# A change to a kernel

A Trainium2 kernel in raw Bass. Each change is traced through the code before it is run; then its result is given, and at the end why.

## The inputs

From the reference program:

~~~python
kernel_name = 'mk_adj_preln_d1_adj_256_a331c0'
_drawn_inputs = setup_inputs
def setup_inputs(seed: int = 0):
    np.random.seed(seed)
    _w = jnp.asarray
    def _rec_inputs():
        import jax
        import jax.numpy as jnp
        _gk = jax.random.key(seed)
        x = -0.0005146 + 1 * jax.random.normal(jax.random.fold_in(_gk, 1), (8, 2048, 256), jnp.float32)
        _w = (1.0 + jnp.arange(2048, dtype=jnp.float32)) ** -0.5
        _w = _w / _w.mean()
        _pij = jnp.clip(0.00195312 * _w[:, None] * _w[None, :], 0.0, 1.0)
        _a = jax.random.uniform(jax.random.fold_in(_gk, 2), (8, 2048, 2048)) < _pij
        adj = _a.astype(jnp.int32)
        return x, adj
    x, adj = _rec_inputs()
    def _L0_gnn_setup():
        import jax, jax.numpy as jnp
        import numpy as np
        B, N, C, OUT, S = (4, 2048, 256, 256, 25)
        DENSITY = 0.008
        key = jax.random.key(seed)
        kA, kX, kW = jax.random.split(key, 3)
        A = jax.random.bernoulli(kA, DENSITY, (B, N, N)).astype(jnp.int32)
        X = jax.random.normal(kX, (B, N, C), dtype=jnp.float32)
        W = jax.random.normal(kW, (2 * C, OUT), dtype=jnp.float32) * np.float32(1.0 / np.sqrt(2 * C))
        b = jnp.zeros((OUT,), dtype=jnp.float32)
        return {'A': A, 'X': X, 'W': W, 'b': b}
    _L0_gnn_all = _L0_gnn_setup()
    _L0_gnn_in = {k: v for k, v in _L0_gnn_all.items() if k in ('W', 'b', )}
    del _L0_gnn_all
    return {
        "x": x,
        "adj": adj,
        "L0_gnn_W": _L0_gnn_in["W"],
        "L0_gnn_b": _L0_gnn_in["b"],
    }
def setup_inputs(seed=0):
    import zlib
    import numpy as np
    out = dict(_drawn_inputs(seed))
    spreads = {'L0_gnn_b': (0.0, 0.1)}
    factors = {}
    for name, (base, spread) in spreads.items():
        noise = np.random.default_rng([zlib.crc32(name.encode()), seed]).standard_normal(out[name].shape)
        drawn = base * np.exp(spread * noise) if base else spread * noise
        out[name] = jnp.asarray(drawn.astype(out[name].dtype))
    for name, factor in factors.items():
        out[name] = (out[name] * factor).astype(out[name].dtype)
    return out
~~~

## The kernel

This version passes the check below. Parts that the changes do not touch are left out, as marked.

~~~python
from contextlib import ExitStack
import concourse.bass as bass
from concourse import mybir
ALU = mybir.AluOpType
ACT = mybir.ActivationFunctionType
F32 = mybir.dt.float32
BF16 = mybir.dt.bfloat16
I32 = mybir.dt.int32
U32 = mybir.dt.uint32
I16 = mybir.dt.int16
U16 = mybir.dt.uint16
I8 = mybir.dt.int8
U8 = mybir.dt.uint8
AX_X = mybir.AxisListType.X
P = 128
S = 25
LIGHT = 8
GROUP = 16
QT = 4
RING_A, RING_B = 8, 2
SINGLE = 8
RING_ADJ, RING_AGG = 3, 3
SKIP = 1 << 20
CREDIT = 32
EPS = 1e-5
def value(batch, per_batch, more):
    return batch * per_batch + more
def due(level):
    return not isinstance(level, int) or level > 0
def user_before(n, ring, per_batch):
# ... lines 31 to 40 left out
def build(nc, x, adj, w, b, out):
    B, N, C = x.shape
    OUT = w.shape[1]
    NT = N // P
    NQ = NT // QT
    NG = N // GROUP
    WORDS = N // 32
    KC = 2 * C // P
    NV = S + 1
    NSLOT = S - 1
    NGRP = (NSLOT - SINGLE) // 4
    COLS = 2 * LIGHT + 2
    HG = 32
    assert NT == 16 and NG == P and C == OUT == 256 and KC == 4
    x_rows = x.rearrange("b (t p) c -> b p t c", p=P)
    out_rows = out.rearrange("b (t p) c -> b p t c", p=P)
    adj_rows = adj.rearrange("b (t p) j -> b t p j", p=P)
    h_dram = [nc.dram_tensor(f"h_table{i}", [N, C], F32).ap() for i in range(2)]
    agg_dram = [nc.dram_tensor(f"agg_table{i}", [N, C], F32).ap() for i in range(2)]
    bits_dram = nc.dram_tensor("bits_table", [N, WORDS], U32).ap()
# ... lines 61 to 63 left out
    with ExitStack() as ctx:
        def sb(name, shape, dt):
            return ctx.enter_context(nc.sbuf_tensor(name, shape, dt))
        def ps(name, shape):
            return ctx.enter_context(nc.psum_tensor(name, shape, F32))
        def sem(name):
            return ctx.enter_context(nc.semaphore(name))
        ident = sb("ident", [P, P], F32)
        before = sb("before", [P, P], BF16)
# ... lines 73 to 87 left out
        tile_no = sb("tile_no", [P, NT], F32)
        xs = sb("xs", [P, 2, NT, C], F32)
        adj_in = sb("adj_in", [P, RING_ADJ, N], I32)
        signs = sb("signs", [P, 2, QT, N], I8)
        work_a = sb("work_a", [P, QT * N // 8], U32)
        work_b = sb("work_b", [P, QT * N // 8], U32)
# ... lines 94 to 146 left out
        const_dve = sem("const_dve")
        x_landed = [sem(f"x_landed{i}") for i in range(NQ)]
        adj_landed = [sem(f"adj_landed{i}") for i in range(RING_ADJ)]
        signed = sem("signed")
        pack_step = sem("pack_step")
        signs_used = sem("signs_used")
        bits_packed = sem("bits_packed")
        bits_stored = sem("bits_stored")
# ... lines 155 to 169 left out
        idx_ready = sem("idx_ready")
        bufs_zeroed = sem("bufs_zeroed")
        agg_zeroed = sem("agg_zeroed")
        gathered_first = sem("gathered_first")
        gathered = [sem(f"gathered{i}") for i in range(RING_A)]
        slot_maxed = sem("slot_maxed")
        group_step = sem("group_step")
        rest_maxed = sem("rest_maxed")
        scattered = [sem(f"scattered{i}") for i in range(NQ)]
        agg_landed = [sem(f"agg_landed{i}") for i in range(NQ)]
        h_ready = sem("h_ready")
        turned = sem("turned")
        joined = sem("joined")
        y_ready = sem("y_ready")
        y_copied = sem("y_copied")
        y_added = sem("y_added")
        out_stored = [sem(f"out_stored{i}") for i in range(NQ)]
        passed_pool, passed_dve, passed_act, passed_pe = [sem(f"passed_{e}") for e in ("pool", "dve", "act", "pe")]
        block = ctx.enter_context(nc.Block())
        @block.sync
        def _(sp):
            sp.dma_start(w_sb[:, :, :], w.rearrange("(k p) n -> p k n", p=P)).then_inc(const_landed, 16)
            sp.dma_start(b_sb[:, :], b.rearrange("(a n) -> a n", a=1)).then_inc(const_landed, 16)
            def load_x(nb, par):
                for q in range(NQ):
                    if due(level := value(nb, 16, -16)):
                        sp.wait_ge(out_stored[q], level)
                    sp.dma_start(xs[:, par, q * QT:(q + 1) * QT, :],
                                 x_rows[nb, :, q * QT:(q + 1) * QT, :]).then_inc(x_landed[q], 16)
            def load_adj(nb, t0, t1):
                for t in range(t0, t1):
                    if due(level := value(nb, NT, user_before(t, RING_ADJ, NT) + 1)):
                        sp.wait_ge(signed, level)
                    sp.dma_start(adj_in[:, t % RING_ADJ, :], adj_rows[nb, t]).then_inc(adj_landed[t % RING_ADJ], 16)
            def iteration(i, par, with_next=True):
                load_adj(i + 1, 8, NT)
                if with_next:
                    load_adj(i + 2, 0, RING_ADJ)
                load_x(i + 1, 1 - par)
                if with_next:
                    load_adj(i + 2, RING_ADJ, 8)
            load_adj(0, 0, 8)
            iteration(-1, 1)
            iteration(0, 0)
            with sp.Fori(0, B // 2 - 2) as pair:
                iteration(pair * 2 + 1, 1)
                iteration(pair * 2 + 2, 0)
            iteration(B - 3, 1)
            iteration(B - 2, 0, with_next=False)
            sp.wait_ge(bits_stored, B * 16)
            for s in out_stored:
                sp.wait_ge(s, B * 16)
            for s in h_stored:
                sp.wait_ge(s, B * 16 * NQ)
            for s in scattered:
                sp.wait_ge(s, B * 16 * QT)
        @block.gpsimd
        def _(pool):
            g = nc.gpsimd
            g.iota(iota_i[:, :], pattern=[[1, P]], base=0, channel_multiplier=0).then_inc(const_pool, 1)
            g.iota(position[:, :], pattern=[[1, N]], base=0, channel_multiplier=0).then_inc(const_pool, 1)
            g.iota(row_in_tile[:, :], pattern=[[0, 1]], base=0, channel_multiplier=1,
                   allow_small_or_imprecise_dtypes=True).then_inc(const_pool, 1)
            g.memset(ident[:, :], 0.0).then_inc(const_pool, 1)
            g.memset(before[:, :], 0.0).then_inc(const_pool, 1)
            pool.wait_ge(const_pool, 5)
            g.affine_select(out=ident[:, :], in_=ident[:, :], compare_op=ALU.not_equal, fill=1.0, base=0,
# ... lines 237 to 239 left out
            def gather(dst, par, column, s):
                pool.indirect_dma_start(dst, None, h_dram[par], bass.IndirectOffsetOnAxis(ap=column, axis=0),
                                        bounds_check=N - 1, oob_is_err=False).then_inc(s, 16)
            def past_two(n, one):
# ... lines 244 to 258 left out
            def heavy(i, par):
# ... lines 260 to 264 left out
                with pool.If(n > 0):
                    for t in range(NT):
                        with pool.If(n > t // 2):
                            pool.indirect_dma_start(
                                heavy_bits[:, t, :], None, bits_dram,
                                bass.IndirectOffsetOnAxis(ap=perm[:, par, t:t + 1], axis=0),
                                bounds_check=N - 1, oob_is_err=False).then_inc(heavy_landed, 16)
                    pool.sem_inc(passed_pool, 1)
            def scatter(b_, par):
# ... lines 274 to 277 left out
                for t in range(NT):
                    pool.indirect_dma_start(
                        agg_dram[par], bass.IndirectOffsetOnAxis(ap=perm[:, par, t:t + 1], axis=0),
                        agg[:, t, :], None, bounds_check=N - 1, oob_is_err=False,
                    ).then_inc(scattered[t // QT], 16)
            def first_slot(i, par):
                n = pool.value_load(n_tiles[0:1, par, S - 1:S], min_val=0, max_val=NT)
                def one(t):
                    if t % QT == 0:
                        pool.wait_ge(agg_zeroed, value(i, NQ, t // QT + 1))
                        pool.sem_inc(passed_pool, 1)
                    gather(agg[:, t, :], par, idx[:, par, 0, t:t + 1], gathered_first)
# ... lines 290 to 296 left out
            def one_slot(i, par, k):
# ... lines 298 to 302 left out
                with pool.If(n > 0):
# ... lines 304 to 311 left out
                    pool.sem_inc(passed_pool, 1)
            def four_slots(i, par, g):
                k0 = SINGLE + 1 + 4 * g
                n = pool.value_load(n_tiles[0:1, par, S - 1 - k0:S - k0], min_val=0, max_val=NT)
                def four(t):
                    for k in range(k0, k0 + 4):
                        gather(buf_a[:, (k - 1) % RING_A, t, :], par, idx[:, par, k, t:t + 1],
                               gathered[(k - 1) % RING_A])
                with pool.If(n > 0):
                    pool.wait_ge(slot_maxed, value(i, NSLOT, k0 + 3 - RING_A))
                    pool.sem_inc(passed_pool, 1)
                    four(0)
                    with pool.If(n > 1):
                        four(1)
                    with pool.If(n > 2):
                        for k in range(k0, k0 + 4):
                            if k - RING_B < k0:
                                pool.wait_ge(slot_maxed, value(i, NSLOT, min(k - RING_B, k0 - 1)))
                            else:
                                pool.wait_ge(rest_maxed, pool.snap(rest_done, min_val=0, max_val=60000) + (k - RING_B - k0 + 1))
                            pool.sem_inc(passed_pool, 1)
                            past_two(n, lambda t: gather(buf_b[:, k % RING_B, t - 2, :], par, idx[:, par, k, t:t + 1],
                                                         gathered[(k - 1) % RING_A]))
                        pool.reg_add(rest_done, rest_done, 4)
                    pool.sem_inc(passed_pool, 1)
            def slots(i, par):
                pool.wait_ge(idx_ready, value(i, 1, 1))
                pool.sem_inc(passed_pool, 1)
                for s in h_stored:
                    pool.wait_ge(s, value(i, 16 * NQ, 16 * NQ))
                    pool.sem_inc(passed_pool, 1)
                first_slot(i, par)
# ... lines 344 to 347 left out
                for g4 in range(NGRP):
                    four_slots(i, par, g4)
            def iteration(i, par, with_next=True):
                slots(i, par)
                if with_next:
                    heavy(i + 1, 1 - par)
                scatter(i, par)
            rest_done = pool.alloc_register("rest_done")
            pool.reg_mov(rest_done, 0)
            heavy(0, 0)
            iteration(0, 0)
            with pool.Fori(0, B // 2 - 1) as pair:
                iteration(pair * 2 + 1, 1)
                iteration(pair * 2 + 2, 0)
            iteration(B - 1, 1, with_next=False)
        @block.scalar
        def _(act):
            a = nc.scalar
            act.wait_ge(const_dve, 10)
            act.wait_ge(const_landed, 32)
            def zero_bufs(i):
                if due(level := value(i, NSLOT, 0)):
                    act.wait_ge(slot_maxed, level)
                    act.sem_inc(passed_act, 1)
                zb = zeros[:, :].unsqueeze(1)
                a.activation(buf_a[:, :, :, :].rearrange("p r t c -> p (r t) c"),
                             zb.to_broadcast([P, RING_A * 2, C]), ACT.Copy)
                a.activation(buf_b[:, :, :, :].rearrange("p r t c -> p (r t) c"),
                             zb.to_broadcast([P, RING_B * (NT - 2), C]), ACT.Copy).then_inc(bufs_zeroed, 1)
            def zero_agg(i):
                for q in range(NQ):
                    if due(level := value(i, 16 * QT, 0)):
                        act.wait_ge(scattered[q], level)
                    a.activation(agg[:, q * QT:(q + 1) * QT, :],
                                 zeros[:, :].unsqueeze(1).to_broadcast([P, QT, C]),
                                 ACT.Copy).then_inc(agg_zeroed, 1)
            def sign_quad(nb, q):
                if due(level := value(nb, NQ, q - 1)):
                    act.wait_ge(signs_used, level)
                for t in range(q * QT, (q + 1) * QT):
                    act.wait_ge(adj_landed[t % RING_ADJ],
                                value(nb, 16 * len(range(t % RING_ADJ, NT, RING_ADJ)), 16 * (t // RING_ADJ) + 16))
                    a.activation(
                        signs[:, q % 2, t % QT, :].rearrange("p (w j e) -> p w e j", j=8, e=4),
                        adj_in[:, t % RING_ADJ, :].rearrange("p (w e j) -> p w e j", e=4, j=8),
                        ACT.Sign).then_inc(signed, 1)
            def store_bits(nb):
                act.wait_ge(bits_packed, value(nb, NQ, NQ))
                act.sem_inc(passed_act, 1)
                if due(level := value(nb, 1, 0)):
                    act.wait_ge(idx_ready, level)
                    act.sem_inc(passed_act, 1)
                act.dma_start(bits_rows, bits[:, :, :]).then_inc(bits_stored, 16)
            def norm(nb, par, half):
                t0, t1 = half * NT // 2, (half + 1) * NT // 2
                act.wait_ge(stats_ready, value(nb, 2, half + 1))
                a.activation(std[:, t0:t1], mean_var[:, t0:t1, 1], ACT.Sqrt, bias=eps[:, :]).then_inc(std_ready, 1)
                if due(level := value(nb, NSLOT, -NSLOT)):
                    act.wait_ge(slot_maxed, level)
                    act.sem_inc(passed_act, 1)
                act.wait_ge(norm_ready, value(nb, 2, half + 1))
                act.sem_inc(passed_act, 1)
                for pair_t in range(t0 // 2, t1 // 2):
                    if due(level := value(nb, 16 * NQ, 16 * (pair_t // 2))):
                        act.wait_ge(h_stored[pair_t % 2], level)
                        act.sem_inc(passed_act, 1)
                    for t in range(2 * pair_t, 2 * pair_t + 2):
                        a.activation(h_out[:, pair_t % 2, t % 2, :], xs[:, par, t, :], ACT.Relu,
                                     bias=shift[:, par, t:t + 1], scale=rstd[:, par, t:t + 1]).then_inc(h_written, 1)
                    act.wait_ge(h_written, value(nb, NT, 2 * pair_t + 2))
                    act.sem_inc(passed_act, 1)
                    act.dma_start(h_rows[par][:, 2 * pair_t:2 * pair_t + 2, :],
                                  h_out[:, pair_t % 2, :, :]).then_inc(h_stored[pair_t % 2], 16)
            def load_agg(b_, par, q):
                if q == 0:
                    for s in scattered:
                        act.wait_ge(s, value(b_, 16 * QT, 16 * QT))
                        act.sem_inc(passed_act, 1)
                act.wait_ge(y_added, value(b_, NQ, user_before(q, RING_AGG, NQ) + 1 + CREDIT))
                act.sem_inc(passed_act, 1)
                act.dma_start(agg_in[:, q % RING_AGG, :, :], agg_rows[par][:, q * QT:(q + 1) * QT, :]).then_inc(agg_landed[q], 16)
            def h_again(b_, par, t):
                act.wait_ge(turned, value(b_, NT, t - 1 + CREDIT))
                a.activation(h_tile[:, t % 2, :], xs[:, par, t, :], ACT.Relu, bias=shift[:, par, t:t + 1],
                             scale=rstd[:, par, t:t + 1]).then_inc(h_ready, 1)
            def join(b_, t):
                act.wait_ge(y_ready, value(b_, NT, t - 1 + CREDIT))
                act.wait_ge(turned, value(b_, NT, t + 1 + CREDIT))
                act.sem_inc(passed_act, 1)
                a.activation(joined_t[:, t % 2, :], turned_ps[t % 2][:, :], ACT.Copy).then_inc(joined, 1)
            def relu_y(b_, t):
                act.wait_ge(y_ready, value(b_, NT, t + 1 + CREDIT))
                a.activation(agg_in[:, t // QT % RING_AGG, t % QT, :], y_ps[t % 2][:, :], ACT.Relu).then_inc(y_copied, 1)
            def store_out(b_, par, q):
                act.wait_ge(y_added, value(b_, NQ, q + 1 + CREDIT))
                act.sem_inc(passed_act, 1)
                act.dma_start(out_rows[b_, :, q * QT:(q + 1) * QT, :],
                              xs[:, par, q * QT:(q + 1) * QT, :]).then_inc(out_stored[q], 16)
            def quad_c(b_, par, q):
                if 0 < q < NQ - 1:
                    load_agg(b_, par, q + 1)
                h_again(b_, par, q * QT)
                for t in range(q * QT, (q + 1) * QT):
                    if t + 1 < (q + 1) * QT:
                        h_again(b_, par, t + 1)
                    join(b_, t)
                    if t > q * QT:
                        relu_y(b_, t - 1)
                relu_y(b_, t)
            def iteration(i, par, with_a=True, with_next=True, with_b=True, with_c=True):
                other = 1 - par
                if with_b:
                    zero_agg(i)
                if with_c:
                    load_agg(i - 1, other, 0)
                    load_agg(i - 1, other, 1)
                if with_b:
                    zero_bufs(i)
                if with_c:
                    quad_c(i - 1, other, 0)
                if with_a:
                    sign_quad(i + 1, 2)
                if with_c:
                    quad_c(i - 1, other, 1)
                    store_out(i - 1, other, 0)
                if with_a:
                    sign_quad(i + 1, 3)
                if with_c:
                    quad_c(i - 1, other, 2)
                    store_out(i - 1, other, 1)
                    quad_c(i - 1, other, 3)
                    store_out(i - 1, other, 2)
                if with_a:
                    norm(i + 1, other, 0)
                if with_c:
                    store_out(i - 1, other, 3)
                if with_a:
                    norm(i + 1, other, 1)
                    store_bits(i + 1)
                    if with_next:
                        sign_quad(i + 2, 0)
                        sign_quad(i + 2, 1)
            act.sem_inc(joined, CREDIT)
            act.sem_inc(y_copied, CREDIT)
            sign_quad(0, 0)
            sign_quad(0, 1)
            iteration(-1, 1, with_b=False, with_c=False)
            iteration(0, 0, with_c=False)
            with act.Fori(0, B // 2 - 2) as pair:
                iteration(pair * 2 + 1, 1)
                iteration(pair * 2 + 2, 0)
            iteration(B - 3, 1)
            iteration(B - 2, 0, with_next=False)
            iteration(B - 1, 1, with_a=False)
            iteration(B, 0, with_a=False, with_b=False)
        @block.tensor
        def _(pe):
            pe.wait_ge(const_pool, 7)
            pe.wait_ge(const_dve, 10)
            pe.wait_ge(const_landed, 32)
            def turn(b_, t):
                pe.wait_ge(joined, value(b_, NT, t - 1 + CREDIT))
                pe.wait_ge(h_ready, value(b_, NT, t + 1))
                pe.sem_inc(passed_pe, 1)
                if t % QT == 0:
                    pe.wait_ge(agg_landed[t // QT], value(b_, 16, 16))
                    pe.sem_inc(passed_pe, 1)
                for c in range(KC):
                    src = h_tile[:, t % 2, c * P:(c + 1) * P] if c < 2 else agg_in[:, t // QT % RING_AGG, t % QT, (c - 2) * P:(c - 1) * P]
# ... lines 517 to 527 left out
            def products(b_):
                for q in range(NQ):
                    for t in range(q * QT, (q + 1) * QT):
                        turn(b_, t)
                        if t % QT:
                            multiply(b_, t - 1)
                    multiply(b_, t)
            def rank_rows(nb):
                pe.wait_ge(onehot_ready, value(nb, 1, 1))
                flat = onehot[:, :, :].rearrange("p v t -> p (v t)")
                nc.tensor.matmul(before_ps[:, :], before[:, :], flat, start=True, stop=True)
                nc.tensor.matmul(total_ps[:, :], ones_bf[:, :], flat, start=True, stop=True).then_inc(hist_ready, 1)
                for s in range(NT):
                    pe.wait_ge(select_ready, value(nb, NT, s + 1))
                    for d in range(NT):
                        last = nc.tensor.matmul(
                            ranked_ps[:, d * COLS:(d + 1) * COLS], select[:, s % 2, d * P:(d + 1) * P],
                            carried[:, s, :], start=(s == 0 and d == 0), stop=(s == NT - 1), skip_group_check=True)
                    last.then_inc(carried_step, 1)
            pe.sem_inc(turned, CREDIT)
            pe.sem_inc(y_ready, CREDIT)
            rank_rows(0)
            rank_rows(1)
            with pe.Fori(0, B // 2 - 1) as pair:
                products(pair * 2)
                rank_rows(pair * 2 + 2)
                products(pair * 2 + 1)
                rank_rows(pair * 2 + 3)
            products(B - 2)
            products(B - 1)
        @block.vector
        def _(dve):
# ... lines 560 to 592 left out
            PACK = 7
            def pack_quad(nb, q):
                def step(n):
                    return value(nb, PACK * NQ, PACK * q + n)
                s = signs[:, q % 2, :, :].rearrange("p t n -> p (t n)").bitcast(U32)
                dve.wait_ge(signed, value(nb, NT, (q + 1) * QT))
                v.tensor_scalar(s, s, 0x01010101, None, ALU.bitwise_and).then_inc(pack_step, 1)
                if due(level := value(nb, NQ, q)):
                    dve.wait_ge(found_ready, level)
                    dve.sem_inc(passed_dve, 1)
                dve.wait_ge(pack_step, step(1))
                two = s.rearrange("p (n two) -> p n two", two=2)
                v.scalar_tensor_tensor(half1, two[:, :, 1], 1, two[:, :, 0], ALU.logical_shift_left,
                                       ALU.bitwise_or).then_inc(pack_step, 1)
                dve.wait_ge(pack_step, step(2))
                dve.sem_inc(passed_dve, 1)
                dve.sem_inc(signs_used, 1)
                two = half1.rearrange("p (n two) -> p n two", two=2)
                v.scalar_tensor_tensor(half2, two[:, :, 1], 2, two[:, :, 0], ALU.logical_shift_left,
                                       ALU.bitwise_or).then_inc(pack_step, 1)
                if q == 0:
                    if due(level := value(nb, 16, 0)):
                        dve.wait_ge(bits_stored, level)
                dve.wait_ge(pack_step, step(3))
                dve.sem_inc(passed_dve, 1)
                two = half2.rearrange("p (n two) -> p n two", two=2)
                quad = bits[:, q * QT:(q + 1) * QT, :]
                v.scalar_tensor_tensor(quad.rearrange("p t w -> p (t w)"), two[:, :, 1], 4, two[:, :, 0],
                                       ALU.logical_shift_left, ALU.bitwise_or).then_inc(pack_step, 1)
                dve.wait_ge(pack_step, step(4))
                dve.sem_inc(passed_dve, 1)
                dve.sem_inc(bits_packed, 1)
                v.scalar_tensor_tensor(keys[:, :, :], quad.bitcast(U16), 128.0,
                                       group_no[:, :].unsqueeze(1).to_broadcast([P, QT, NG]),
                                       ALU.mult, ALU.add).then_inc(pack_step, 1)
                dve.wait_ge(pack_step, step(5))
                dve.sem_inc(passed_dve, 1)
                for t in range(QT):
                    ins = v.max(top_groups[:, t, :], keys[:, t, :])
                ins.then_inc(pack_step, 1)
                dve.wait_ge(pack_step, step(6))
                v.tensor_tensor(cand[:, :, :, :].rearrange("p t g i -> p (t g) i"),
                                top_groups[:, :, :].rearrange("p t g -> p (t g)").unsqueeze(2).to_broadcast([P, QT * 8, GROUP]),
                                pick[:, :].unsqueeze(1).to_broadcast([P, QT * 8, GROUP]),
                                ALU.bitwise_and).then_inc(pack_step, 1)
                dve.wait_ge(pack_step, step(7))
                dve.sem_inc(passed_dve, 1)
                for t in range(QT):
                    ins = v.max(found[:, q * QT + t, :], cand[:, t, :, :].rearrange("p g i -> p (g i)"))
                ins.then_inc(found_ready, 1)
            NORM = 6
            def norm_stats(nb, par, half):
                t0, t1 = half * NT // 2, (half + 1) * NT // 2
                for q in range(2 * half, 2 * half + 2):
                    dve.wait_ge(x_landed[q], value(nb, 16, 16))
                    dve.sem_inc(passed_dve, 1)
                for t in range(t0, t1):
                    ins = v.bn_stats(stats[:, t, :], xs[:, par, t, :])
                ins.then_inc(norm_step, 1)
                if due(level := value(nb, 2, half - 1)):
                    dve.wait_ge(std_ready, level)
                    dve.sem_inc(passed_dve, 1)
                dve.wait_ge(norm_step, value(nb, NORM, 3 * half + 1))
                dve.sem_inc(passed_dve, 1)
                for t in range(t0, t1):
                    ins = v.bn_aggr(mean_var[:, t, :], stats[:, t, :])
                ins.then_inc(stats_ready, 1)
            def norm_scale(nb, par, half):
                t0, t1 = half * NT // 2, (half + 1) * NT // 2
                if due(level := value(nb, NT, -NT)):
                    dve.wait_ge(h_ready, level)
                    dve.sem_inc(passed_dve, 1)
                dve.wait_ge(std_ready, value(nb, 2, half + 1))
                v.reciprocal(rstd[:, par, t0:t1], std[:, t0:t1]).then_inc(norm_step, 1)
                dve.wait_ge(norm_step, value(nb, NORM, 3 * half + 2))
                v.scalar_tensor_tensor(shift[:, par, t0:t1], mean_var[:, t0:t1, 0], -1.0, rstd[:, par, t0:t1], ALU.mult,
                                       ALU.mult).then_inc(norm_step, 1)
                dve.wait_ge(norm_step, value(nb, NORM, 3 * half + 3))
                dve.sem_inc(norm_ready, 1)
            RANK = 34
            def count_rows(nb, steps):
                f2 = found[:, :, :].rearrange("p t k -> p (t k)")
                dve.wait_ge(found_ready, value(nb, NQ, NQ))
                dve.sem_inc(passed_dve, 1)
                v.tensor_copy(found_f[:, :], f2).then_inc(found_step, steps.up())
                dve.wait_ge(found_step, steps.now)
                dve.sem_inc(passed_dve, 1)
                v.tensor_scalar(found_f[:, :].bitcast(I32), found_f[:, :].bitcast(I32), 23, None,
                                     ALU.logical_shift_right).then_inc(found_step, steps.up())
                v.tensor_scalar(f2, f2, 127, None, ALU.bitwise_and).then_inc(found_step, steps.up())
                dve.wait_ge(found_step, steps.now)
                dve.sem_inc(passed_dve, 1)
                if due(level := value(nb, NT, 0)):
                    dve.wait_ge(carried_step, level)
                v.tensor_copy(carried[:, :, 0:LIGHT], found[:, :, :]).then_inc(found_step, steps.up())
# ... lines 688 to 700 left out
                dve.sem_inc(passed_dve, 1)
                v.tensor_scalar(pb, pb, 0x3333, None, ALU.bitwise_and).then_inc(found_step, steps.up())
                dve.wait_ge(found_step, steps.now)
                dve.sem_inc(passed_dve, 1)
# ... lines 705 to 707 left out
                v.tensor_scalar(pb, pa, 4, 0x0F0F, ALU.logical_shift_right, ALU.bitwise_and).then_inc(found_step, steps.up())
                v.tensor_scalar(pa, pa, 0x0F0F, None, ALU.bitwise_and).then_inc(found_step, steps.up())
                dve.wait_ge(found_step, steps.now)
                dve.sem_inc(passed_dve, 1)
# ... lines 712 to 726 left out
                dve.sem_inc(passed_dve, 1)
                v.tensor_scalar(count[:, :], count[:, :], float(S), None, ALU.min).then_inc(found_step, steps.up())
                dve.wait_ge(found_step, steps.now)
                dve.sem_inc(passed_dve, 1)
                if due(level := value(nb, 1, 0)):
                    dve.wait_ge(hist_ready, level)
                v.tensor_tensor(onehot[:, :, :], count[:, :].unsqueeze(1).to_broadcast([P, NV, NT]),
                                counts_down[:, :].unsqueeze(2).to_broadcast([P, NV, NT]),
                                ALU.is_equal).then_inc(onehot_ready, 1)
            def rank_rows(nb, steps):
                dve.wait_ge(hist_ready, value(nb, 1, 1))
                v.tensor_tensor_scan(cum[:, :], ones_f[:, :], total_ps[:, :], 0.0, ALU.mult, ALU.add).then_inc(found_step, steps.up())
                dve.wait_ge(found_step, steps.now)
                dve.sem_inc(passed_dve, 1)
                v.tensor_tensor(spot[:, :], cum[:, :], total_ps[:, :], ALU.subtract).then_inc(found_step, steps.up())
                dve.wait_ge(found_step, steps.now)
                dve.sem_inc(passed_dve, 1)
                v.tensor_tensor(spot[:, :], spot[:, :], before_ps[:, :], ALU.add).then_inc(found_step, steps.up())
                dve.wait_ge(found_step, steps.now)
                dve.sem_inc(passed_dve, 1)
                v.tensor_tensor(spot[:, :], spot[:, :], onehot[:, :, :].rearrange("p v t -> p (v t)"), ALU.mult).then_inc(found_step, steps.up())
                dve.wait_ge(found_step, steps.now)
                dve.sem_inc(passed_dve, 1)
                v.tensor_reduce(rank[:, :], spot[:, :].rearrange("p (v t) -> p t v", v=NV), AX_X, ALU.add).then_inc(found_step, steps.up())
                dve.wait_ge(found_step, steps.now)
                dve.sem_inc(passed_dve, 1)
            def select_rows(nb):
                for s in range(NT):
                    if due(level := value(nb, NT, s - 1)):
                        dve.wait_ge(carried_step, level)
                    v.tensor_scalar(select[:, s % 2, :], position[:, :], rank[:, s:s + 1], None,
                                    ALU.is_equal).then_inc(select_ready, 1)
            def index_rows(nb, par, steps):
                for s in scattered:
                    if due(level := value(nb, 16 * QT, -16 * QT)):
                        dve.wait_ge(s, level)
                        dve.sem_inc(passed_dve, 1)
                more_than = cum[:, :].rearrange("p (v t) -> p v t", v=NV)
                v.tensor_scalar(tiles_f[:, 0:S], more_than[:, 0:S, NT - 1], float(P - 1), None,
                                ALU.add).then_inc(found_step, steps.up())
                v.tensor_scalar(tiles_f[:, S:S + 1], more_than[:, S - 1 - LIGHT:S - LIGHT, NT - 1], float(2 * P - 1), None,
                                ALU.add).then_inc(found_step, steps.up())
                dve.wait_ge(found_step, steps.now)
                dve.sem_inc(passed_dve, 1)
                v.tensor_scalar(n_tiles[:, par, 0:S], tiles_f[:, 0:S], 7, None,
                                ALU.logical_shift_right).then_inc(found_step, steps.up())
                v.tensor_scalar(n_tiles[:, par, S:S + 1], tiles_f[:, S:S + 1], 8, None,
                                ALU.logical_shift_right).then_inc(found_step, steps.up())
                dve.wait_ge(carried_step, value(nb, NT, NT))
                v.tensor_copy(ranked[:, :, :].rearrange("p t c -> p (t c)"), ranked_ps[:, :]).then_inc(found_step, steps.up())
                dve.wait_ge(found_step, steps.now)
                dve.sem_inc(passed_dve, 1)
                group, bit1 = ranked[:, :, 0:LIGHT], ranked[:, :, LIGHT:2 * LIGHT]
                so = slot_of[:, :].rearrange("p (t k) -> p t k", k=8)
                no = no_slot[:, :].rearrange("p (t k) -> p t k", k=8)
                v.scalar_tensor_tensor(so, group, float(GROUP), bit1, ALU.mult, ALU.add).then_inc(found_step, steps.up())
                v.tensor_scalar(no, bit1, 0.0, float(SKIP), ALU.is_equal, ALU.mult).then_inc(found_step, steps.up())
                v.scalar_tensor_tensor(row_of[:, :], ranked[:, :, 2 * LIGHT + 1], float(P),
                                            ranked[:, :, 2 * LIGHT], ALU.mult, ALU.add).then_inc(found_step, steps.up())
                dve.wait_ge(found_step, steps.now)
                dve.sem_inc(passed_dve, 1)
                v.scalar_tensor_tensor(idx[:, par, 0:LIGHT, :].rearrange("p k t -> p t k"), so, -1.0, no,
                                            ALU.add, ALU.add).then_inc(found_step, steps.up())
                v.tensor_copy(perm[:, par, :], row_of[:, :]).then_inc(found_step, steps.up())
                dve.wait_ge(found_step, steps.now)
                dve.sem_inc(passed_dve, 1)
                dve.sem_inc(ranked_ready, 1)
                assert steps.n == RANK, steps.n
            HEAVY = 37
# ... lines 796 to 878 left out
            def maxed(lo, hi, k):
                src = buf_a[:, (k - 1) % RING_A, lo:hi, :] if hi <= 2 else buf_b[:, k % RING_B, lo - 2:hi - 2, :]
                dst = agg[:, lo:hi, :]
                return v.tensor_tensor(dst, dst, src, ALU.max)
            def slot(i, par, k):
                n = dve.value_load(n_tiles[0:1, par, S - 1 - k:S - k], min_val=0, max_val=NT)
                if k == 1:
                    n0 = dve.value_load(n_tiles[0:1, par, S - 1:S], min_val=0, max_val=NT)
                    dve.reg_add(total_first, total_first, n0 * 16)
                    dve.wait_ge(agg_zeroed, value(i, NQ, NQ))
                    dve.sem_inc(passed_dve, 1)
                    dve.wait_ge(bufs_zeroed, value(i, 1, 1))
                    dve.sem_inc(passed_dve, 1)
                    with dve.If(n0 > 0):
                        dve.wait_ge(gathered_first, read(total_first))
                        dve.sem_inc(passed_dve, 1)
                total = totals[(k - 1) % RING_A]
                dve.reg_add(total, total, n * 16)
                if due(level := value(i, NSLOT, k - 1)):
                    dve.wait_ge(slot_maxed, level)
                    dve.sem_inc(passed_dve, 1)
                with dve.If(n > 0):
                    dve.wait_ge(gathered[(k - 1) % RING_A], read(total))
                    dve.sem_inc(passed_dve, 1)
                    with dve.If(n > 1):
                        with dve.If(n > 2):
                            with dve.If(n > 4):
                                with dve.If(n > 8):
                                    maxed(8, NT, k)
                                maxed(4, 8, k)
                            maxed(2, 4, k)
                        maxed(1, 2, k)
                    dve.sem_inc(passed_dve, 1)
                maxed(0, 1, k).then_inc(slot_maxed, 1)
            def four_slots(i, par, g4):
                k0 = SINGLE + 1 + 4 * g4
                r = (k0 - 1) % RING_A
                n = dve.value_load(n_tiles[0:1, par, S - 1 - k0:S - k0], min_val=0, max_val=NT)
                dve.wait_ge(slot_maxed, value(i, NSLOT, k0 - 1))
                dve.sem_inc(passed_dve, 1)
                for j in range(4):
                    dve.reg_add(totals[r + j], totals[r + j], n * 16)
                with dve.If(n > 0):
                    with dve.If(n > 2):
                        for j in range(4):
                            dve.wait_ge(gathered[r + j], read(totals[r + j]))
                            dve.sem_inc(passed_dve, 1)
                            with dve.If(n > 4):
                                with dve.If(n > 8):
                                    maxed(8, NT, k0 + j)
                                maxed(4, 8, k0 + j)
                            maxed(2, 4, k0 + j).then_inc(rest_maxed, 1)
                            dve.reg_add(rest_done, rest_done, 1)
                            dve.wait_ge(rest_maxed, read(rest_done))
                            dve.sem_inc(passed_dve, 1)
                    for j in range(4):
                        dve.wait_ge(gathered[r + j], read(totals[r + j]))
                        dve.sem_inc(passed_dve, 1)
                def fold(t):
                    return v.tensor_tensor(buf_a[:, r:r + 2, t, :], buf_a[:, r:r + 2, t, :], buf_a[:, r + 2:r + 4, t, :],
                                           ALU.max)
                with dve.If(n > 1):
                    fold(1)
                fold(0).then_inc(group_step, 1)
                dve.wait_ge(group_step, value(i, 2 * NGRP, 2 * g4 + 1))
                dve.sem_inc(passed_dve, 1)
                with dve.If(n > 1):
                    maxed(1, 2, k0)
                maxed(0, 1, k0).then_inc(group_step, 1)
                dve.wait_ge(group_step, value(i, 2 * NGRP, 2 * g4 + 2))
                dve.sem_inc(passed_dve, 1)
                with dve.If(n > 1):
                    maxed(1, 2, k0 + 1)
                maxed(0, 1, k0 + 1).then_inc(slot_maxed, 4)
            def add_x(b_, par, q):
                dve.wait_ge(y_copied, value(b_, NT, (q + 1) * QT + CREDIT))
                quad = xs[:, par, q * QT:(q + 1) * QT, :]
                v.tensor_tensor(quad, quad, agg_in[:, q % RING_AGG, :, :], ALU.add).then_inc(y_added, 1)
            def iteration(i, par, with_a=True, with_b=True, with_c=True):
                nb, other = i + 1, 1 - par
                steps = Steps(nb * RANK)
                if with_a:
                    pack_quad(nb, 0)
                    pack_quad(nb, 1)
                if with_c:
                    add_x(i - 1, other, 0)
                if with_a:
                    pack_quad(nb, 2)
                if with_b:
                    slot(i, par, 1)
                if with_c:
                    add_x(i - 1, other, 1)
                if with_a:
                    pack_quad(nb, 3)
                if with_b:
                    slot(i, par, 2)
                if with_c:
                    add_x(i - 1, other, 2)
                if with_b:
                    slot(i, par, 3)
                if with_a:
                    norm_stats(nb, other, 0)
                if with_b:
                    slot(i, par, 4)
                if with_a:
                    norm_scale(nb, other, 0)
                if with_c:
                    add_x(i - 1, other, 3)
                if with_b:
                    slot(i, par, 5)
                if with_a:
                    count_rows(nb, steps)
                if with_b:
                    slot(i, par, 6)
                if with_a:
                    norm_stats(nb, other, 1)
                if with_b:
                    slot(i, par, 7)
                if with_a:
                    norm_scale(nb, other, 1)
                if with_b:
                    slot(i, par, 8)
                if with_a:
                    rank_rows(nb, steps)
                if with_b:
                    four_slots(i, par, 0)
                if with_a:
                    select_rows(nb)
                if with_b:
                    four_slots(i, par, 1)
                    four_slots(i, par, 2)
                if with_a:
                    index_rows(nb, other, steps)
                if with_b:
                    four_slots(i, par, 3)
                if with_a:
                    heavy_rows(nb, other)
            iteration(-1, 1, with_b=False, with_c=False)
            iteration(0, 0, with_c=False)
            with dve.Fori(0, B // 2 - 1) as pair:
                iteration(pair * 2 + 1, 1)
                iteration(pair * 2 + 2, 0)
            iteration(B - 1, 1, with_a=False)
            iteration(B, 0, with_a=False, with_b=False)
_INS = ["x", "adj", "L0_gnn_W", "L0_gnn_b"]
def kernel(**inputs):
    import numpy as _np
    import concourse.bacc as _bacc
    from concourse import mybir as _mybir
    from concourse.bass_utils import run_bass_kernel_spmd as _run
    nc = _bacc.Bacc("TRN2", target_bir_lowering=False, num_devices=1)
    arrays, args = {}, []
    for name in _INS:
        a = _np.ascontiguousarray(inputs[name])
        arrays[f"in_{name}_dram"] = a
        args.append(nc.dram_tensor(f"in_{name}_dram", a.shape, _mybir.dt.from_np(a.dtype), kind="ExternalInput").ap())
    shape = tuple(inputs["x"].shape)
    args.append(nc.dram_tensor("out_dram", shape, _mybir.dt.float32, kind="ExternalOutput").ap())
# ... lines 1037 to 1040 left out
~~~

## The check

Each version is built for the chip and then run in the instruction-level simulator with its race detector on. The run must end, and the outputs must be finite and agree with the reference within bounds. A version can fail by a data race, a semaphore race, a deadlock, NaN or inf, wrong values, a read of memory that it has not written, or a refusal by the build. The simulator fills memory that was never written with NaN and refuses most reads of bytes that still belong to an earlier tile.

## Change 1, to the kernel above

~~~diff
--- before.py
+++ after.py
@@ -190,12 +190,11 @@
         def _(sp):
             sp.dma_start(w_sb[:, :, :], w.rearrange("(k p) n -> p k n", p=P)).then_inc(const_landed, 16)
             sp.dma_start(b_sb[:, :], b.rearrange("(a n) -> a n", a=1)).then_inc(const_landed, 16)
-            def load_x(nb, par):
-                for q in range(NQ):
-                    if due(level := value(nb, 16, -16)):
-                        sp.wait_ge(out_stored[q], level)
-                    sp.dma_start(xs[:, par, q * QT:(q + 1) * QT, :],
-                                 x_rows[nb, :, q * QT:(q + 1) * QT, :]).then_inc(x_landed[q], 16)
+            def load_x(nb, par, q):
+                if due(level := value(nb, 16, -16)):
+                    sp.wait_ge(out_stored[q], level)
+                sp.dma_start(xs[:, par, q * QT:(q + 1) * QT, :],
+                             x_rows[nb, :, q * QT:(q + 1) * QT, :]).then_inc(x_landed[q], 16)
             def load_adj(nb, t0, t1):
                 for t in range(t0, t1):
                     if due(level := value(nb, NT, user_before(t, RING_ADJ, NT) + 1)):
@@ -204,13 +203,22 @@
             def iteration(i, par, with_next=True):
                 load_adj(i + 1, 8, NT)
                 if with_next:
-                    load_adj(i + 2, 0, RING_ADJ)
-                load_x(i + 1, 1 - par)
+                    load_adj(i + 2, 0, 3)
+                load_x(i + 1, 1 - par, 0)
                 if with_next:
-                    load_adj(i + 2, RING_ADJ, 8)
-            load_adj(0, 0, 8)
-            iteration(-1, 1)
-            iteration(0, 0)
+                    load_adj(i + 2, 3, 5)
+                load_x(i + 1, 1 - par, 1)
+                if with_next:
+                    load_adj(i + 2, 5, 8)
+                load_x(i + 1, 1 - par, 2)
+                load_x(i + 1, 1 - par, 3)
+            load_adj(0, 0, NT)
+            for q in range(NQ):
+                load_x(0, 0, q)
+            load_adj(1, 0, NT)
+            for q in range(NQ):
+                load_x(1, 1, q)
+            load_adj(2, 0, 8)
             with sp.Fori(0, B // 2 - 2) as pair:
                 iteration(pair * 2 + 1, 1)
                 iteration(pair * 2 + 2, 0)
@@ -381,16 +389,17 @@
                     a.activation(agg[:, q * QT:(q + 1) * QT, :],
                                  zeros[:, :].unsqueeze(1).to_broadcast([P, QT, C]),
                                  ACT.Copy).then_inc(agg_zeroed, 1)
-            def sign_quad(nb, q):
-                if due(level := value(nb, NQ, q - 1)):
-                    act.wait_ge(signs_used, level)
-                for t in range(q * QT, (q + 1) * QT):
-                    act.wait_ge(adj_landed[t % RING_ADJ],
-                                value(nb, 16 * len(range(t % RING_ADJ, NT, RING_ADJ)), 16 * (t // RING_ADJ) + 16))
-                    a.activation(
-                        signs[:, q % 2, t % QT, :].rearrange("p (w j e) -> p w e j", j=8, e=4),
-                        adj_in[:, t % RING_ADJ, :].rearrange("p (w e j) -> p w e j", e=4, j=8),
-                        ACT.Sign).then_inc(signed, 1)
+            def sign_tile(nb, t):
+                if t % QT == 0:
+                    if due(level := value(nb, NQ, t // QT - 1)):
+                        act.wait_ge(signs_used, level)
+                        act.sem_inc(passed_act, 1)
+                act.wait_ge(adj_landed[t % RING_ADJ],
+                            value(nb, 16 * len(range(t % RING_ADJ, NT, RING_ADJ)), 16 * (t // RING_ADJ) + 16))
+                a.activation(
+                    signs[:, t // QT % 2, t % QT, :].rearrange("p (w j e) -> p w e j", j=8, e=4),
+                    adj_in[:, t % RING_ADJ, :].rearrange("p (w e j) -> p w e j", e=4, j=8),
+                    ACT.Sign).then_inc(signed, 1)
             def store_bits(nb):
                 act.wait_ge(bits_packed, value(nb, NQ, NQ))
                 act.sem_inc(passed_act, 1)
@@ -443,7 +452,7 @@
                 act.sem_inc(passed_act, 1)
                 act.dma_start(out_rows[b_, :, q * QT:(q + 1) * QT, :],
                               xs[:, par, q * QT:(q + 1) * QT, :]).then_inc(out_stored[q], 16)
-            def quad_c(b_, par, q):
+            def quad_c(b_, par, q, sign_of=None, sign_t=0, signs_a_tile=0):
                 if 0 < q < NQ - 1:
                     load_agg(b_, par, q + 1)
                 h_again(b_, par, q * QT)
@@ -451,46 +460,44 @@
                     if t + 1 < (q + 1) * QT:
                         h_again(b_, par, t + 1)
                     join(b_, t)
+                    for n in range(signs_a_tile):
+                        sign_tile(sign_of, sign_t + t % QT * signs_a_tile + n)
                     if t > q * QT:
                         relu_y(b_, t - 1)
                 relu_y(b_, t)
             def iteration(i, par, with_a=True, with_next=True, with_b=True, with_c=True):
                 other = 1 - par
+                with_next = with_a and with_next
                 if with_b:
+                    zero_bufs(i)
                     zero_agg(i)
                 if with_c:
                     load_agg(i - 1, other, 0)
                     load_agg(i - 1, other, 1)
-                if with_b:
-                    zero_bufs(i)
-                if with_c:
-                    quad_c(i - 1, other, 0)
-                if with_a:
-                    sign_quad(i + 1, 2)
-                if with_c:
+                    quad_c(i - 1, other, 0, i + 1, 8, 2 * with_a)
                     quad_c(i - 1, other, 1)
                     store_out(i - 1, other, 0)
-                if with_a:
-                    sign_quad(i + 1, 3)
-                if with_c:
-                    quad_c(i - 1, other, 2)
+                    quad_c(i - 1, other, 2, i + 2, 0, 1 * with_next)
                     store_out(i - 1, other, 1)
-                    quad_c(i - 1, other, 3)
+                    quad_c(i - 1, other, 3, i + 2, 4, 1 * with_next)
                     store_out(i - 1, other, 2)
+                elif with_a:
+                    for t in range(8, NT):
+                        sign_tile(i + 1, t)
                 if with_a:
                     norm(i + 1, other, 0)
+                    store_bits(i + 1)
                 if with_c:
                     store_out(i - 1, other, 3)
                 if with_a:
                     norm(i + 1, other, 1)
-                    store_bits(i + 1)
-                    if with_next:
-                        sign_quad(i + 2, 0)
-                        sign_quad(i + 2, 1)
+                if not with_c and with_next:
+                    for t in range(8):
+                        sign_tile(i + 2, t)
             act.sem_inc(joined, CREDIT)
             act.sem_inc(y_copied, CREDIT)
-            sign_quad(0, 0)
-            sign_quad(0, 1)
+            for t in range(8):
+                sign_tile(0, t)
             iteration(-1, 1, with_b=False, with_c=False)
             iteration(0, 0, with_c=False)
             with act.Fori(0, B // 2 - 2) as pair:
@@ -750,8 +757,8 @@
                 v.tensor_reduce(rank[:, :], spot[:, :].rearrange("p (v t) -> p t v", v=NV), AX_X, ALU.add).then_inc(found_step, steps.up())
                 dve.wait_ge(found_step, steps.now)
                 dve.sem_inc(passed_dve, 1)
-            def select_rows(nb):
-                for s in range(NT):
+            def select_rows(nb, s0, s1):
+                for s in range(s0, s1):
                     if due(level := value(nb, NT, s - 1)):
                         dve.wait_ge(carried_step, level)
                     v.tensor_scalar(select[:, s % 2, :], position[:, :], rank[:, s:s + 1], None,
@@ -960,56 +967,54 @@
                 if with_a:
                     pack_quad(nb, 0)
                     pack_quad(nb, 1)
-                if with_c:
-                    add_x(i - 1, other, 0)
-                if with_a:
                     pack_quad(nb, 2)
+                    pack_quad(nb, 3)
                 if with_b:
                     slot(i, par, 1)
                 if with_c:
-                    add_x(i - 1, other, 1)
-                if with_a:
-                    pack_quad(nb, 3)
+                    add_x(i - 1, other, 0)
                 if with_b:
                     slot(i, par, 2)
                 if with_c:
-                    add_x(i - 1, other, 2)
+                    add_x(i - 1, other, 1)
+                if with_a:
+                    count_rows(nb, steps)
                 if with_b:
                     slot(i, par, 3)
+                if with_c:
+                    add_x(i - 1, other, 2)
+                if with_a:
+                    rank_rows(nb, steps)
+                if with_b:
+                    slot(i, par, 4)
                 if with_a:
                     norm_stats(nb, other, 0)
                 if with_b:
-                    slot(i, par, 4)
-                if with_a:
-                    norm_scale(nb, other, 0)
+                    slot(i, par, 5)
                 if with_c:
                     add_x(i - 1, other, 3)
-                if with_b:
-                    slot(i, par, 5)
-                if with_a:
-                    count_rows(nb, steps)
+                if with_a:
+                    select_rows(nb, 0, NT // 2)
                 if with_b:
                     slot(i, par, 6)
                 if with_a:
+                    norm_scale(nb, other, 0)
+                    select_rows(nb, NT // 2, NT)
+                if with_b:
+                    slot(i, par, 7)
+                if with_a:
+                    index_rows(nb, other, steps)
+                if with_b:
+                    slot(i, par, 8)
+                    four_slots(i, par, 0)
+                if with_a:
                     norm_stats(nb, other, 1)
                 if with_b:
-                    slot(i, par, 7)
+                    four_slots(i, par, 1)
                 if with_a:
                     norm_scale(nb, other, 1)
                 if with_b:
-                    slot(i, par, 8)
-                if with_a:
-                    rank_rows(nb, steps)
-                if with_b:
-                    four_slots(i, par, 0)
-                if with_a:
-                    select_rows(nb)
-                if with_b:
-                    four_slots(i, par, 1)
                     four_slots(i, par, 2)
-                if with_a:
-                    index_rows(nb, other, steps)
-                if with_b:
                     four_slots(i, par, 3)
                 if with_a:
                     heavy_rows(nb, other)
~~~

### Trace

**Step 1, hunks in order.**
- SP: `load_x` handles one quad. In the steady loop it is interleaved with `load_adj(i+2, 3, 5)` and `(5, 8)`. The prologue loads adj 0 whole, x 0, adj 1 whole, x 1, then adj 2 tiles 0-7. Touches xs, adj_in, x_landed, adj_landed, out_stored, signed.
- ACT: `sign_quad` becomes `sign_tile`, with an added `sem_inc(passed_act, 1)`. Touches signs, signs_used.
- ACT: `quad_c` runs `sign_tile` between `join` and `relu_y`. `zero_bufs` goes ahead of `zero_agg` and the agg loads. `store_bits` goes between the norm halves.
- DVE: `select_rows` takes a range. The iteration packs all four quads first. count, rank, select and index move earlier, and add_x, norm_stats and norm_scale shift between the slots.

**Step 2, tile coverage on SP and ACT.** B=8, so the Fori covers i=1..4.
- SP before the loop gives adj 0 and 1 whole and adj 2 tiles 0-7. At i=1 it loads adj 2 tiles 8-15 and adj 3 tiles 0-7. At i=5 it loads adj 6 tiles 8-15 and adj 7 tiles 0-7. At i=6 it loads adj 7 tiles 8-15.
- ACT signs 0:0-7. Iteration -1 signs 0:8-15, then 1:0-7. Iteration 0 signs 1:8-15, then 2:0-7.
- At i=1, quad_c 0 has `2 * with_a` per tile: t=0 gives 8,9, t=1 gives 10,11, t=2 gives 12,13, t=3 gives 14,15. quad_c 2 signs 3:0-3 and quad_c 3 signs 3:4-7.
- At i=6 `with_next` is False, so the count is 0. At i=7 and 8 `with_next = with_a and with_next` gives 0 everywhere. Load and sign orders match.

**Step 3, can the prologue stall?** adj 0 tile 15 waits for tile 12 signed. Tile 12 waits signs_used 2, given by DVE packs 0 and 1, which need only tiles 0-7. x 0 follows. SP then reaches adj 1 tile 3, which waits signed 17. ACT gives that after both halves of norm(0), which need x 0, already issued. DVE in iteration -1 does packs, count, rank, stats 0, select 0-7, scale 0, select 8-15, index, stats 1, scale 1. PE starts with `rank_rows(0)`, so it serves them. store_bits(0) is issued after norm half 0, ahead of heavy_rows(0). x 1 comes after adj 1 tile 15, which needs 1:12 signed, which needs signs_used 6 from DVE iteration 0 packs. Those precede any need for x 1. `value(1, 16, -16)` is 0, so no out_stored wait. No cycle.

**Step 4, the steady SP/ACT cycle, i=1.** SP loads 2:8-15 as ACT signs in quad_c 0, then 3:0-2. It then waits out_stored[0] 16, from store_out(0,0), issued by ACT after quad_c 1. Then 3:3 and 3:4 wait for 3:0 and 3:1 signed, in quad_c 2. quad_c 2 needs 3:0-3, and all are ahead of load_x 1. load_x 1 needs store_out(0,1), after quad_c 2. Then 3:5-7 load, of which 5 waits for 3:2, and quad_c 3 needs them. load_x 2 needs store_out(0,2) after quad_c 3. load_x 3 needs store_out(0,3), after norm(2,0) and store_bits(2). norm(2,0) needs x quads 0 and 1 only. Had load_x 1 stood ahead of tile 3, it would hang; `load_adj(i + 2, 3, 5)` closes this.

**Step 5, DVE blocked in packs 2 and 3 while add_x 0 waits behind.** Pack 2 needs 2:8-11 signed, in quad_c(0,0). Reaching it needs load_agg(0,0) and (0,1), whose y_added levels concern the previous batch only, and scattered from Pool, whose batch 0 work needs nothing from DVE or ACT past iteration 0. Tile 8 waits `value(2, 4, 1)` = 9, pack(2,0). Tile 12 waits 10, pack(2,1). Both packs use tiles already signed. quad_c 1 calls load_agg q=2, whose slot 2 had no earlier user in this batch. load_agg q=3 in quad_c 2 needs one y_added of this batch, add_x 0. DVE does that after slot 1, whose waits are agg_zeroed, bufs_zeroed and the gathers, all produced ahead of quad_c. Closed.

**Step 6, DVE rank_rows ahead of add_x 3.** `dve.wait_ge(hist_ready, value(nb, 1, 1))` needs PE, which runs `products(i-1)` entire before rank_rows(i+1). Does products need anything behind this wait? Quad 3 needs agg_landed[3], which needs add_x 0, done. store_out 1 and 2 need y_added 2 and 3; add_x 1 and add_x 2 both precede rank_rows. The signs in quads 2 and 3 wait signs_used `value(i+2, 4, -1)` and `value(i+2, 4, 0)`, from packs 2 and 3 of i+1, done at the top. The multiply lines are partly omitted, but relu_y needs no add_x. PE finishes; no cycle.

**Step 7, norm.** norm_stats 0 wants x quads 0 and 1; out_stored[1] needs add_x 1 only. norm_scale 0 waits h_ready 16*i, given by the end of quad_c 3, so rstd and shift of that parity are free. norm_stats 1 wants quad 3, hence store_out 3, hence norm(i+1,0) and store_bits. norm_scale 0 and add_x 3 are earlier on DVE, so both proceed. The order stats0, scale0, stats1, scale1 keeps the levels of norm_step, and the std_ready waits still match.

**Step 8, buffers in the moved DVE pieces.** Packs 2 and 3 rewrite half1 after `dve.wait_ge(found_ready, level)` for the previous pack. count_rows waits found_ready 4 of nb. Its order with rank and index is kept, so found_step levels agree. select alternates on carried_step s-1, and the split at 8 keeps s absolute. index_rows writes idx, perm and n_tiles of parity `other`, last used by batch i-1; `dve.wait_ge(s, level)` at 64*i on every scattered covers those readers. Omitted lines hide whether scratch is aliased, in count_rows and heavy_rows; nothing printed shows it.

**Step 9, PSUM.** PE's histogram matmuls and DVE's reads can now overlap ACT's last relu_y, since count no longer follows add_x 3. Do y_ps and before_ps or total_ps share a bank? The Trainium skill's PSUM page says different banks do not collide. The allocations are omitted. turned_ps needs a bank each, y_ps at most two, and the three rank tensors (416, 416, 288 fp32) one each: 7 of 8 fit. Nothing printed shows sharing.

**Step 10, ACT moves.** zero_bufs waits slot_maxed 24*i, so every DVE read of the buffers is done; DVE waits both zeroing semaphores before slot 1. First_slot and one_slot are partly omitted, but first_slot waits for agg_zeroed itself, as slot 1 on DVE does, so neither relies on bufs_zeroed for the zeroing of agg, and the new order removes no wait. Is there a semaphore race on x_landed[q]? load_x(nb+1) comes only after store_out(nb-1), issued after norm(nb) used stats of nb. adj_landed slots have one load in flight, by `signed`. Final waits on SP are unchanged.

**Step 11, weighing.** No cycle or unordered access was found. The riskiest new access is the SP load of x quad 1 between adjacency tiles, tied to the signs inside quad_c 2. `load_adj(i + 2, 3, 5)` ahead of it closes it. The residual risk is PSUM bank sharing or aliased scratch in omitted lines. The forecast is a pass.

Verdict before the run: it passes the check (chance of passing: 86 in 100).

### Result

The version passed the check.

## Why change 1 passed

A near version deadlocked:

~~~text
DeadlockException: Deadlock detected!
simulate(): machine quiescent with 41 timeline(s) still parked — deadlock:
  core 0 I-13264: parked on SemWait { wait: SyncWait { sync_type: semaphore, id: 123, ant_name: Some("stats_ready"), wait_mode: sem_ge_imm, wait_value: Some(1), wait_reg: None }, receive_overhead_ns: 8 }
  core 0 I-15243: parked on SemWait { wait: SyncWait { sync_type: semaphore, id: 119, ant_name: Some("select_ready"), wait_mode: sem_ge_imm, wait_value: Some(1), wait_reg: None }, receive_overhead_ns: 29 }
~~~

From that version to this one:

~~~diff
--- before.py
+++ after.py
@@ -213,7 +213,11 @@
                 load_x(i + 1, 1 - par, 2)
                 load_x(i + 1, 1 - par, 3)
-            load_adj(0, 0, 8)
-            iteration(-1, 1)
-            iteration(0, 0)
+            load_adj(0, 0, NT)
+            for q in range(NQ):
+                load_x(0, 0, q)
+            load_adj(1, 0, NT)
+            for q in range(NQ):
+                load_x(1, 1, q)
+            load_adj(2, 0, 8)
             with sp.Fori(0, B // 2 - 2) as pair:
                 iteration(pair * 2 + 1, 1)
~~~

The easiest place to break is the start-up. The rule comes from the code: SP issues in program order, and adjacency tile 3 of batch 1 reuses the ring slot of tile 0, so its load waits for `signed` 16 + 1 = 17. In `iteration(-1, ...)` ACT signs batch 1 only in the last branch, `if not with_c and with_next`, after both halves of `norm(0)`. Half 0 needs `stats_ready` 1, and `norm_stats` waits for x quads 0 and 1.

The near version ran the steady `iteration(-1, 1)` at start-up. It put `load_adj(i + 2, 3, 5)` before `load_x(i + 1, 1 - par, 1)`. SP waited for a sign behind norm, norm waited for DVE, and DVE waited for x quad 1, still unissued. The message fits: a wait on `stats_ready` 1 (ACT), and one on `select_ready` 1 (PE), since DVE runs `norm_stats` before `select_rows`. It does not print the SP and DVE waits, so those links are read from the code.

Here `load_x(0, 0, q)` for all q precedes `load_adj(1, 0, NT)`. `load_x(1, 1, q)` may follow it, because ACT signs tiles 8 to 15 of batch 1 before `norm(1)`. From i = 1 the order is sound, since `quad_c` 2 signs the next batch before norm. The kernel before the change issued all of `load_x` before adjacency tile 3.

On a chip. No chip run of this version is shown, and a pass in the simulator leaves that open.

The trace in hindsight. The forecast was right. Step 3 decided it: `signed` 17 comes after both halves of norm(0), with x 0 "already issued". Step 11 named the steady loop as riskiest, while the near run broke at start-up, which step 3 had closed.
Step 5 is false in "all produced ahead of quad_c": the gathers run on Pool and no printed ACT wait puts them before `quad_c`; slot 1 also waits on `slot_maxed`. Its conclusion stands on the printed lines, as no printed wait of those gathers needs `quad_c`; part of `one_slot` is left out.
Step 7 is false in "out_stored[1] needs add_x 1 only": ACT issues that store after `quad_c` 2, whose `load_agg` of quad 3 also needs add_x 0.
Step 10 is false for batch 1 in "load_x(nb+1) comes only after store_out(nb-1)": the level there is 0, so no store is waited for. What orders `load_x(1, 1, q)` after the use of x 0 is the wait on `signed` in `load_adj(1, 0, NT)`, which ACT satisfies only after `norm(0)`.
Steps 8 and 9 rested on left-out allocations, and step 9's count of 7 banks is a guess. The pass settles them for the simulator only.

To carry over. When loads from one queue are interleaved more finely, replay the first trips separately: an order that holds while the consumer signs early can deadlock in a start-up trip where it signs only after the step that needs the later load.
